# A change to a kernel

A Trainium2 kernel in Tile for eight cores. Each change is traced through the code before it is run; then its result is given, and at the end why.

## The inputs

From the reference program:

~~~python
kernel_name = 'mk_adj_resnorm_d2_adj_r2_981c21'
_drawn_inputs = setup_float32
def setup_float32(seed: int=0):
    np.random.seed(seed)
    _w = jnp.asarray
    def _rec_inputs():
        import jax
        import jax.numpy as jnp
        _gk = jax.random.key(0)
        x = -0.0002928 + 1 * jax.random.normal(jax.random.fold_in(_gk, 1), (4096, 256), jnp.float32)
        _a = jax.random.bernoulli(jax.random.fold_in(_gk, 2), 0.00195312, (4096, 4096))
        _a = jnp.logical_or(_a, jnp.eye(4096, dtype=bool))
        _af = _a.astype(jnp.float32)
        _af = _af * jax.random.uniform(jax.random.fold_in(_gk, 3), (4096, 4096), jnp.float32, 0.05, 1)
        adj = _af
        return (x, adj)
    x, adj = _rec_inputs()
    def _L0_gnn_setup():
        import jax, jax.numpy as jnp
        import numpy as np
        N_NODES = 4096
        DIM = 256
        key = jax.random.key(0)
        k1, k2, k3, k4 = jax.random.split(key, 4)
        x = jax.random.normal(k1, (N_NODES, DIM), dtype=jnp.float32)
        adj = jax.random.uniform(k2, (N_NODES, N_NODES), dtype=jnp.float32)
        bound = 1.0 / np.sqrt(DIM)
        W = jax.random.uniform(k3, (DIM, DIM), minval=-bound, maxval=bound, dtype=jnp.float32)
        b = jax.random.uniform(k4, (DIM,), minval=-bound, maxval=bound, dtype=jnp.float32)
        return {'x': x, 'adj': adj, 'W': W, 'b': b}
    _L0_gnn_all = _L0_gnn_setup()
    _L0_gnn_in = {k: v for k, v in _L0_gnn_all.items() if k in ('W', 'b')}
    del _L0_gnn_all
    def _L1_gnn_setup():
        import jax, jax.numpy as jnp
        import numpy as np
        N = 4096
        D = 256
        key = jax.random.key(0)
        ks = jax.random.split(key, 6)
        s = 1.0 / np.sqrt(D)
        return {'x': jax.random.normal(ks[0], (N, D), jnp.float32), 'spatial_encoding': jax.random.normal(ks[1], (N, N), jnp.float32), 'edge_encoding': jax.random.normal(ks[2], (N, N), jnp.float32), 'Wq': jax.random.normal(ks[3], (D, D), jnp.float32) * s, 'bq': jnp.zeros((D,), jnp.float32), 'Wk': jax.random.normal(ks[4], (D, D), jnp.float32) * s, 'bk': jnp.zeros((D,), jnp.float32), 'Wv': jax.random.normal(ks[5], (D, D), jnp.float32) * s, 'bv': jnp.zeros((D,), jnp.float32)}
    _L1_gnn_all = _L1_gnn_setup()
    _L1_gnn_in = {k: v for k, v in _L1_gnn_all.items() if k in ('Wq', 'bq', 'Wk', 'bk', 'Wv', 'bv')}
    del _L1_gnn_all
    return {'x': x, 'adj': adj, 'L0_gnn_W': _L0_gnn_in['W'], 'L0_gnn_b': _L0_gnn_in['b'], 'L1_gnn_Wq': _L1_gnn_in['Wq'], 'L1_gnn_bq': _L1_gnn_in['bq'], 'L1_gnn_Wk': _L1_gnn_in['Wk'], 'L1_gnn_bk': _L1_gnn_in['bk'], 'L1_gnn_Wv': _L1_gnn_in['Wv'], 'L1_gnn_bv': _L1_gnn_in['bv']}
def setup_float32(seed=0):
    import zlib
    import numpy as np
    out = dict(_drawn_inputs(seed))
    spreads = {'L1_gnn_bq': (0.0, 0.8), 'L1_gnn_bk': (0.0, 0.8), 'L1_gnn_bv': (0.0, 0.1)}
    factors = {}
    for name, (base, spread) in spreads.items():
        noise = np.random.default_rng([zlib.crc32(name.encode()), seed]).standard_normal(out[name].shape)
        drawn = base * np.exp(spread * noise) if base else spread * noise
        out[name] = jnp.asarray(drawn.astype(out[name].dtype))
    for name, factor in factors.items():
        out[name] = (out[name] * factor).astype(out[name].dtype)
    return out
def setup_inputs():
    return {k: jnp.asarray(v).astype(jnp.bfloat16) for k, v in setup_float32(0).items()}
~~~

## The kernel

This version passes the check below.

~~~python
from concourse import bass, mybir
from concourse.masks import make_identity
from concourse.replica_groups import get_cc_xor_peer_info
BF = mybir.dt.bfloat16
F32 = mybir.dt.float32
ACT = mybir.ActivationFunctionType
ALU = mybir.AluOpType
ET = mybir.EngineType
P = 128
N = 4096
D = 256
NC = 16
NB = 4
R = 8
ZLO = 1e-25
ZHI = 1e30
ALL_GOOD = 0x46000000
def input_shard_spec():
    return {}
def exact_max_pass(tc, cst, GX, GV, xs, ident, adj, out, big, accp, fp):
    nc = tc.nc
    xv = xs[:].rearrange("p c e d -> p (c e d)").rearrange("p (c n) -> p c n", c=2)
    xw = xv.rearrange("p c (a r h i e) -> p c h e a r i", a=4, r=R, h=2, i=32, e=2)
    for b in range(NB):
        for c in range(2):
            nc.vector.tensor_copy(
                xw[:, c, b // 2, b % 2],
                GX[b][:, :, c * P:(c + 1) * P].rearrange("p r (a i) -> p a r i", a=4))
    with tc.For_i(0, N, P) as n:
        an = fp.tile([P, N], BF, name="f_an")
        nc.gpsimd.dma_start(out=an[:], in_=adj[bass.ds(n, P), :])
        xt = fp.tile([P, 2, P], BF, name="f_xt")
        nc.vector.tensor_copy(xt[:], xv[:, :, bass.ds(n, P)])
        pq = big.tile([P, 2, P], F32, name="bg")
        for cd in range(2):
            for c in range(2):
                nc.tensor.matmul(pq[:, cd, :], cst["M"][:, c, cd * P:(cd + 1) * P], xt[:, c, :],
                                 start=(c == 0), stop=(c == 1))
        q = fp.tile([P, 2, P], BF, name="f_q")
        for cd in range(2):
            nc.scalar.activation(q[:, cd, :], pq[:, cd, :], ACT.Identity, bias=cst["cq"][:, cd:cd + 1])
        anv = an[:].rearrange("p (a r h i e) -> p r h e a i", a=4, r=R, h=2, i=32, e=2)
        sc = fp.tile([P, NB, R, P], F32, name="f_sc")
        for kb in range(NB):
            for r4 in range(0, R, 4):
                ps = big.tile([P, 4, P], F32, name="bg")
                for c in range(2):
                    nc.tensor.matmul(ps[:], q[:, c, :], GX[kb][:, r4:r4 + 4, c * P:(c + 1) * P],
                                     start=(c == 0), stop=(c == 1))
                for k in range(4):
                    nc.vector.tensor_tensor(
                        sc[:, kb, r4 + k, :].rearrange("p (a i) -> p a i", a=4),
                        ps[:, k, :].rearrange("p (a i) -> p a i", a=4),
                        anv[:, r4 + k, kb // 2, kb % 2], ALU.add)
        m = fp.tile([P, 1], F32, name="f_m")
        nc.vector.tensor_reduce(m[:], sc[:].rearrange("p b r i -> p (b r i)"), mybir.AxisListType.X, ALU.max)
        nc.vector.tensor_scalar(m[:], m[:], -2.0, None, ALU.mult)
        pr = an[:].rearrange("p (t i) -> p t i", i=P)
        nc.scalar.activation(pr, sc[:].rearrange("p b r i -> p (b r) i"), ACT.Exp, scale=2.0, bias=m[:])
        av = accp.tile([P, D + 1], F32, name="acc")
        for kb in range(NB):
            for r4 in range(0, R, 4):
                pp = big.tile([P, 4, P], BF, name="bg")
                for k in range(4):
                    nc.tensor.transpose(pp[:, k, :], pr[:, kb * R + r4 + k, :], ident[:])
                pt = fp.tile([P, 4, P], BF, name="f_pt")
                nc.vector.tensor_copy(pt[:], pp[:])
                for k in range(4):
                    nc.tensor.matmul(av[:], pt[:, k, :], GV[kb][:, r4 + k, 0:D + 1],
                                     start=(kb == 0 and r4 == 0 and k == 0),
                                     stop=(kb == NB - 1 and r4 == 4 and k == 3))
        px = big.tile([P, D], BF, name="bg")
        for c in range(2):
            nc.tensor.transpose(px[:, c * P:(c + 1) * P], xt[:, c, :], ident[:])
        h = fp.tile([P, D], F32, name="f_h")
        nc.vector.tensor_tensor(h[:], px[:], cst["bvb"][:], ALU.add)
        rz = fp.tile([P, 1], F32, name="f_rz")
        nc.vector.reciprocal(rz[:], av[:, D:D + 1])
        nc.vector.scalar_tensor_tensor(h[:], av[:, 0:D], rz[:], h[:], ALU.mult, ALU.add)
        st = fp.tile([P, 6], F32, name="f_st")
        nc.vector.bn_stats(st[:], h[:])
        mv = fp.tile([P, 2], F32, name="f_mv")
        nc.vector.bn_aggr(mv[:], st[:])
        rs = fp.tile([P, 1], F32, name="f_rs")
        nc.vector.tensor_scalar(rs[:], mv[:, 1:2], 1e-5, None, ALU.add)
        nc.gpsimd.tensor_tensor(rs[:], rs[:], cst["mhalf"][:], ALU.pow)
        o = fp.tile([P, D], BF, name="f_o")
        nc.vector.tensor_scalar(o[:], h[:], mv[:, 0:1], rs[:], ALU.subtract, ALU.mult)
        nc.gpsimd.dma_start(out=out[bass.ds(n, P), :], in_=o[:])
def kernel(tc, ins, outs):
    nc = tc.nc
    x, adj = ins["x"], ins["adj"]
    out = outs[0]
    pid = nc.vector.partition_id()
    with (
        tc.sbuf_pool(name="const", bufs=1) as cp,
        tc.sbuf_pool(name="work", bufs=4) as wp,
        tc.sbuf_pool(name="pt", bufs=5) as ptp,
        tc.sbuf_pool(name="fb", bufs=1) as fp,
        tc.psum_pool(name="big", bufs=4) as big,
        tc.psum_pool(name="acc", bufs=2) as acca,
        tc.psum_pool(name="accb", bufs=2) as accb,
    ):
        GX = [cp.tile([P, R, D], BF, name=f"GX{b}") for b in range(NB)]
        GV = [cp.tile([P, R, D + 2], BF, name=f"GV{b}") for b in range(NB)]
        O = [cp.tile([P, R, D], BF, name=f"O{b}") for b in range(NB)]
        F = cp.tile([P, R, 2 * NB], BF, name="F")
        fl = cp.tile([P, 2 * NB], BF, name="fl")
        rz4 = cp.tile([P, NB], F32, name="rz4")
        cst = {}
        with tc.collective(
            replica_groups=[list(range(8))],
            shared_outs=[t[:] for t in GX + GV + O + [F]],
            sems=3 * NB + 1,
        ) as cc, tc.manual_schedule(engines={ET.PE, ET.DVE, ET.Activation, ET.SP, ET.Pool}):
            xs = cp.tile([P, NC, 2, D], BF, name="xs")
            xr = x.rearrange("(a c p e) d -> a p c (e d)", a=4, c=NC, p=32, e=2)
            adr = adj.rearrange("(ai r h p e) (aj n) -> r h aj p e ai n", ai=4, r=R, h=2, p=32, e=2, aj=4)
            adrs = {}
            def my_adj(q):
                if q not in adrs:
                    adrs[q] = adr[bass.ds(q.partition_id(), 1)]
                return adrs[q]
            wl = {}
            ann = {}
            def load_adj(q, h, lo, n):
                t = cp.tile([P, 2, 4, n], BF, name=f"adjn{h}_{lo}")
                for a in range(4):
                    q[a % len(q)].dma_start(out=t[32 * a:32 * a + 32],
                                in_=my_adj(q[a % len(q)])[:, h, a, :, :, :, lo:lo + n].rearrange("o p e a n -> p (o e) a n"))
                ann[h, lo] = t
            def load_x(q, lo, hi):
                s = slice(lo, hi)
                for a in range(4):
                    q.dma_start(out=xs[32 * a:32 * a + 32, s].rearrange("p c e d -> p c (e d)"),
                                in_=xr[a][:, s])
            def load_w(q, k):
                t = cp.tile([P, 2, D], BF, name=k + "_n")
                q.dma_start(out=t[:], in_=ins[k].rearrange("(c p) d -> p c d", p=P))
                wl[k] = t
            sp, act, pool = nc.sync, nc.scalar, nc.gpsimd
            load_x(act, 0, 4)
            load_adj([sp, sp, sp, pool], 0, 0, 256)
            load_adj([sp, pool], 1, 0, 256)
            load_x(pool, 4, 8)
            load_adj([sp], 0, 256, 256)
            ident = cp.tile([P, P], BF, name="ident")
            make_identity(nc, ident[:])
            onesc = cp.tile([P, 1], BF, name="onesc")
            nc.gpsimd.memset(onesc[:], 1.0)
            sel = cp.tile([P, P], BF, name="sel")
            nc.gpsimd.memset(sel[:], 0.0)
            nc.gpsimd.memset(sel[0:1], 1.0)
            mhalf = cp.tile([P, 1], F32, name="mhalf")
            nc.gpsimd.memset(mhalf[:], -0.5)
            cst["mhalf"] = mhalf
            b0 = cp.tile([P, D], BF, name="b0")
            nc.gpsimd.memset(b0[:], 0.0)
            bv = cp.tile([P, D], BF, name="bv")
            nc.gpsimd.memset(bv[:], 0.0)
            bq = cp.tile([P, 2], BF, name="bq")
            load_x(pool, 8, 12)
            load_adj([sp], 0, 512, 256)
            load_x(pool, 12, 16)
            load_adj([sp], 0, 768, 256)
            load_w(sp, "L0_gnn_W")
            load_adj([pool, sp], 1, 256, 256)
            nc.gpsimd.dma_start(out=b0[0:1], in_=ins["L0_gnn_b"].rearrange("(o d) -> o d", o=1))
            load_adj([sp, pool], 1, 512, 256)
            load_w(pool, "L1_gnn_Wv")
            load_w(sp, "L1_gnn_Wq")
            load_w(pool, "L1_gnn_Wk")
            load_adj([sp, pool], 1, 768, 256)
            nc.gpsimd.dma_start(out=bv[0:1], in_=ins["L1_gnn_bv"].rearrange("(o d) -> o d", o=1))
            nc.gpsimd.dma_start(out=bq[:], in_=ins["L1_gnn_bq"].rearrange("(c p) -> p c", p=P))
            warm = cp.tile([P, 512], BF, name="warm")
            nc.vector.memset(warm[:], 0.0)
            pw = big.tile([P, 512], F32, name="bg")
            for _ in range(14):
                nc.tensor.matmul(pw[:], warm[:, 0:P], warm[:], start=True, stop=True)
            wu = cp.tile([P, 1], F32, name="wu")
            nc.scalar.activation(wu[:], warm[:, 0:1], ACT.Exp)
            def transpose_w(name, copy):
                w = wl[name]
                t = cp.tile([P, 2, D], BF, name=name + "_t")
                ps = big.tile([P, 2, D], BF, name="bg")
                for cd in range(2):
                    for cr in range(2):
                        nc.tensor.transpose(ps[:, cd, cr * P:(cr + 1) * P], w[:, cr, cd * P:(cd + 1) * P], ident[:])
                copy(t[:], ps[:])
                return t
            AT = cp.tile([P, NC, NB, P, 2], BF, name="AT")
            AT32 = AT[:].rearrange("p c b i e -> p c b (i e)").bitcast(F32)
            qT = cp.tile([P, 2, NB, P], BF, name="qT")
            x1b = cp.tile([P, NB, D], F32, name="x1b")
            x1s = {}
            def prep_w():
                cst["wt"] = transpose_w("L0_gnn_W", nc.vector.tensor_copy)
            def prep_wv():
                cst["wvt"] = transpose_w("L1_gnn_Wv", nc.scalar.copy)
            def prep_m():
                wq, wk = wl["L1_gnn_Wq"], wl["L1_gnn_Wk"]
                M = cp.tile([P, 2, D], BF, name="M")
                ps = big.tile([P, 2, D], F32, name="bg")
                for cd in range(2):
                    for ce in range(2):
                        nc.tensor.matmul(ps[:, cd, :], wq[:, ce, cd * P:(cd + 1) * P], wk[:, ce, :],
                                         start=(ce == 0), stop=(ce == 1))
                nc.scalar.activation(M[:], ps[:], ACT.Copy, scale=1.0 / 32.0)
                cst["M"] = M
            def prep_c():
                wk = wl["L1_gnn_Wk"]
                cq = cp.tile([P, 2], F32, name="cq")
                ps = big.tile([P, 2], F32, name="bg")
                for cd in range(2):
                    for ce in range(2):
                        nc.tensor.matmul(ps[:, cd:cd + 1], wk[:, ce, cd * P:(cd + 1) * P], bq[:, ce:ce + 1],
                                         start=(ce == 0), stop=(ce == 1))
                nc.scalar.activation(cq[:], ps[:], ACT.Copy, scale=1.0 / 32.0)
                cst["cq"] = cq
            def prep_bv():
                bvb = cp.tile([P, D], F32, name="bvb")
                ps = big.tile([P, D], F32, name="bg")
                nc.tensor.matmul(ps[:], sel[:], bv[:], start=True, stop=True)
                nc.scalar.copy(bvb[:], ps[:])
                cst["bvb"] = bvb
            def bn_stats(h):
                n = h.shape[1]
                sts = [wp.tile([P, 6], F32, name=f"st{k}") for k in range(n)]
                for k in range(n):
                    nc.vector.bn_stats(sts[k][:], h[:, k])
                return sts
            def bn_finish(sts):
                n = len(sts)
                mv = wp.tile([P, n, 2], F32, name="mv")
                rs = wp.tile([P, n], F32, name="rs")
                for k in range(n):
                    nc.vector.bn_aggr(mv[:, k], sts[k][:])
                nc.vector.tensor_scalar(rs[:], mv[:, :, 1], 1e-5, None, ALU.add)
                nc.gpsimd.tensor_tensor(rs[:], rs[:], mhalf[:].to_broadcast([P, n]), ALU.pow)
                return mv, rs
            def layernorm_apply(h, mv, rs, dst, k=0):
                nc.vector.tensor_scalar(dst, h, mv[:, k, 0:1], rs[:, k:k + 1], ALU.subtract, ALU.mult)
            def T(h, lo, n, c0=0, c1=None):
                for c in range(c0, c1 or n // 64, 2):
                    for e in range(2):
                        nc.vector.transpose(
                            out=AT32[:, lo // 64 + c:lo // 64 + c + 2, 2 * h + e, :].rearrange(
                                "p c (a j) -> p a c j", a=4),
                            in_=ann[h, lo][:, e, :, c * 64:c * 64 + 128].bitcast(F32).rearrange(
                                "p a (c j) -> p a c j", j=32))
            agg = {}
            def A(h, lo, hi):
                if lo == 0:
                    agg[h] = [(acca, accb)[h].tile([P, 2, P], F32, name="acc") for _ in range(2)]
                for c in range(lo, hi):
                    for e in range(2):
                        for d in range(2):
                            nc.tensor.matmul(agg[h][d][:], xs[:, c, e, d * P:(d + 1) * P],
                                             AT[:, c, 2 * h:2 * h + 2, :, e],
                                             start=(c == 0 and e == 0), stop=(c == NC - 1 and e == 1))
            def chain(h, psum, tag):
                st = {}
                def s1():
                    at = wp.tile([P, 2, 2, P], BF, name="aggt")
                    nc.scalar.copy(at[:, 0], agg[h][0][:])
                    nc.scalar.copy(at[:, 1], agg[h][1][:])
                    st["at"] = at
                def s2():
                    po = psum.tile([P, 2, D], F32, name=tag)
                    for e in range(2):
                        nc.tensor.matmul(po[:, e], sel[:], b0[:], start=True, stop=False)
                        for c in range(2):
                            nc.tensor.matmul(po[:, e], st["at"][:, c, e], cst["wt"][:, c, :],
                                             start=False, stop=(c == 1))
                    hh = wp.tile([P, 2, D], F32, name="h")
                    nc.vector.scalar_tensor_tensor(
                        hh[:].rearrange("p e d -> p (e d)"), po[:].rearrange("p e d -> p (e d)"), 0.0,
                        xs[:, bass.ds(pid * 2 + h, 1)].rearrange("p o e d -> p (o e d)"), ALU.max, ALU.add)
                    st["h"] = hh
                def s2b():
                    st["sts"] = bn_stats(st["h"])
                def s2c():
                    st["mv"], st["rs"] = bn_finish(st["sts"])
                def s3(e):
                    if e == 0:
                        x1s[h] = cp.tile([P, 2, D], BF, name=f"x1_{h}")
                        st["sx"] = cp.tile([P, 2, D], BF, name=f"sx{h}")
                    layernorm_apply(st["h"][:, e], st["mv"], st["rs"], x1s[h][:, e], e)
                def s4(e):
                    px = psum.tile([P, D], BF, name=tag)
                    for c in range(2):
                        nc.tensor.transpose(px[:, c * P:(c + 1) * P], x1s[h][:, e, c * P:(c + 1) * P], ident[:])
                    nc.scalar.copy(st["sx"][:, e], px[:])
                    exchange(GX[2 * h + e][:], st["sx"][:, e], 2 * h + e)
                def s5(e):
                    if e == 0:
                        st["sv"] = cp.tile([P, 2, D + 2], BF, name=f"sv{h}")
                        nc.gpsimd.memset(st["sv"][:, :, D:], 1.0)
                    pv = psum.tile([P, D], F32, name=tag)
                    for c in range(2):
                        nc.tensor.matmul(pv[:], st["sx"][:, e, c * P:(c + 1) * P], cst["wvt"][:, c, :],
                                         start=(c == 0), stop=(c == 1))
                    nc.scalar.copy(st["sv"][:, e, 0:D], pv[:])
                    exchange(GV[2 * h + e][:], st["sv"][:, e], NB + 2 * h + e)
                def s6():
                    pq = psum.tile([P, 2, 2, P], F32, name=tag)
                    for cd in range(2):
                        for c in range(2):
                            nc.tensor.matmul(pq[:, cd], cst["M"][:, c, cd * P:(cd + 1) * P],
                                             st["sx"][:, :, c * P:(c + 1) * P], start=(c == 0), stop=(c == 1))
                    for cd in range(2):
                        nc.scalar.activation(qT[:, cd, 2 * h:2 * h + 2, :], pq[:, cd], ACT.Identity,
                                             bias=cst["cq"][:, cd:cd + 1])
                return s1, (s2, s2b, s2c), s3, s4, s5, s6
            def exchange(dst, src, sem):
                cc.remote_dma_broadcast_einops(dst, src, remote_sem=cc.sems[sem], repeat="R p f -> S p R f")
                cc.wait_inc(cc.sems[sem], 16, acquire=[dst])
            def to_rank_0(qb, o):
                for arm in tc.SwitchCoreId([ET.Pool, ET.SP]):
                    r = arm.logical % R
                    peers = [get_cc_xor_peer_info(arm.logical - r + k, k, node_id_4=arm.node_id_4) for k in range(R)]
                    peer = peers[r]
                    cc.remote_dma(O[qb][:, r], o[:], remote_sem=cc.sems[2 * NB + qb], pid=peer.peer_pid,
                                  routing_id=peer.peer_routing_id, dma_engine_mask=peer.peer_dma_mask)
                    if r == 0:
                        cc.wait_inc(cc.sems[2 * NB + qb], sum(bin(p.peer_dma_mask).count("1") for p in peers),
                                    acquire=[O[qb][:]])
                        for p in range(0, P, 32):
                            nc.sync.dma_start(out=outr[p // 32, qb // 2, qb % 2], in_=O[qb][p:p + 32])
            def send_flags():
                nc.gpsimd.tensor_scalar(fl[:, 0:NB], rz4[:], 1.0 / ZHI, None, ALU.is_ge)
                nc.gpsimd.tensor_scalar(fl[:, NB:2 * NB], rz4[:], 1.0 / ZLO, None, ALU.is_le)
                exchange(F[:], fl[:], 3 * NB)
            def check_flags():
                cnt = big.tile([1, 2 * R * NB], F32, name="bg")
                nc.tensor.matmul(cnt[:], onesc[:], F[:].rearrange("p r t -> p (r t)"), start=True, stop=True)
                tot = cp.tile([1, 1], F32, name="tot")
                nc.vector.tensor_reduce(tot[:], cnt[:], mybir.AxisListType.X, ALU.add)
                cst["tot"] = tot
            acc = {}
            def attn_steps(q0, nq, blocks, first, last):
                per = 4 // nq
                groups = [(b, r) for b in blocks for r in range(0, R, per)]
                res = []
                for n, (b, r) in enumerate(groups):
                    st = {}
                    def S(b=b, r=r, st=st):
                        ps = big.tile([P, per, nq, P], F32, name="bg")
                        for k in range(per):
                            for c in range(2):
                                nc.tensor.matmul(ps[:, k], GX[b][:, r + k, c * P:(c + 1) * P], qT[:, c, q0:q0 + nq, :],
                                                 start=(c == 0), stop=(c == 1))
                        st["ps"] = ps
                    def E(b=b, r=r, st=st):
                        ps = st["ps"]
                        c0 = r * 2 + b // 2
                        nc.vector.tensor_tensor(ps[:], ps[:], AT[:, c0:c0 + per * 2 - 1:2, q0:q0 + nq, :, b % 2],
                                                ALU.add)
                        pt = ptp.tile([P, per, nq, P], BF, name="pt")
                        nc.scalar.activation(pt[:], ps[:], ACT.Exp, scale=2.0)
                        st["pt"] = pt
                    def V(b=b, r=r, st=st, n=n):
                        if first and n == 0:
                            for q in range(nq):
                                acc[q0 + q] = (acca, accb)[q0 // 2].tile([P, D + 1], F32, name="acc")
                        for k in range(per):
                            for q in range(nq):
                                nc.tensor.matmul(acc[q0 + q][:], st["pt"][:, k, q, :], GV[b][:, r + k, 0:D + 1],
                                                 start=(first and n == 0 and k == 0),
                                                 stop=(last and n == len(groups) - 1 and k == per - 1))
                    res.append((S, E, V))
                return res
            outr = out.rearrange("(a r h p e) d -> a h e p r d", a=4, r=R, h=2, p=32)
            def epilogue(qb):
                h = cp.tile([P, D], F32, name=f"ho{qb}")
                o = cp.tile([P, D], BF, name=f"o{qb}")
                rz = rz4[:, qb:qb + 1]
                rs = cp.tile([P, 1], F32, name=f"rs{qb}")
                st = cp.tile([P, 6], F32, name=f"st{qb}")
                mv = cp.tile([P, 2], F32, name=f"mv{qb}")
                def e1():
                    nc.vector.reciprocal(rz, acc[qb][:, D:D + 1])
                def e2():
                    nc.vector.scalar_tensor_tensor(h[:], acc[qb][:, 0:D], rz, x1b[:, qb, :], ALU.mult, ALU.add)
                def e3():
                    nc.vector.bn_stats(st[:], h[:])
                def e4():
                    nc.vector.bn_aggr(mv[:], st[:])
                def e5(fast=False):
                    nc.vector.tensor_scalar(rs[:], mv[:, 1:2], 1e-5, None, ALU.add)
                    nc.gpsimd.tensor_tensor(rs[:], rs[:], mhalf[:], ALU.pow)
                    if fast:
                        nc.vector.tensor_scalar(o[:, 0:D], h[:], mv[:, 0:1], rs[:], ALU.subtract, ALU.mult)
                    else:
                        nb = cp.tile([P, 1], F32, name=f"nb{qb}")
                        nc.vector.tensor_scalar(nb[:], mv[:, 0:1], -1.0, None, ALU.mult)
                        nc.gpsimd.tensor_tensor(nb[:], nb[:], rs[:], ALU.mult)
                        cst["apply"] = lambda: nc.scalar.activation(o[:, 0:D], h[:], ACT.Identity, scale=rs[:],
                                                                    bias=nb[:])
                def e6():
                    if "apply" in cst:
                        cst.pop("apply")()
                    to_rank_0(qb, o)
                return e1, e2, e3, e4, e5, e6
            c0, c1 = chain(0, big, "bg"), chain(1, accb, "acc")
            T(0, 0, 256)
            T(1, 0, 256)
            T(0, 256, 256)
            T(0, 512, 256)
            T(0, 768, 256)
            A(0, 0, 4)
            A(1, 0, 4)
            A(0, 4, 8)
            A(0, 8, 12)
            A(0, 12, 16)
            c0[0]()
            T(1, 256, 256, 0, 2)
            prep_w()
            T(1, 256, 256, 2, 4)
            A(1, 4, 5)
            T(1, 512, 256, 0, 2)
            for f in c0[1]:
                f()
            T(1, 512, 256, 2, 4)
            A(1, 5, 10)
            prep_wv()
            prep_m()
            c0[2](0)
            c0[2](1)
            c0[3](0)
            c0[3](1)
            prep_c()
            T(1, 768, 256)
            A(1, 10, 12)
            c0[4](0)
            c0[4](1)
            c0[5]()
            prep_bv()
            A(1, 12, 16)
            c1[0]()
            def xb():
                for b in range(NB):
                    nc.gpsimd.tensor_tensor(x1b[:, b, :], x1s[b // 2][:, b % 2], cst["bvb"][:], ALU.add)
            LA = 3
            lo, hi = (0, 1), (2, 3)
            p1 = attn_steps(0, 2, lo, True, False)
            p2 = attn_steps(2, 1, lo, True, False)
            p3 = attn_steps(3, 1, lo, True, False)
            p4 = attn_steps(0, 2, hi, False, True)
            p5 = attn_steps(2, 1, hi, False, True)
            p6 = attn_steps(3, 1, hi, False, True)
            steps = p1 + p2 + p4 + p5 + p3 + p6
            ep = [epilogue(b) for b in range(NB)]
            n4 = len(p1 + p2 + p4) + LA
            n5 = n4 + len(p5)
            pre, mid, post = {}, {}, {}
            def at(d, n, *fs):
                d.setdefault(n, []).extend(fs)
            at(post, 0, c1[1][0], c1[1][1])
            at(post, 1, c1[1][2])
            at(post, 2, lambda: c1[2](0), lambda: c1[2](1))
            at(mid, 5, lambda: c1[3](0), lambda: c1[3](1))
            at(mid, 7, c1[5])
            at(mid, 9, lambda: c1[4](0))
            at(mid, 10, lambda: c1[4](1), xb)
            nE = len(steps) - 1
            for qb, k in ((0, n4), (1, n4 + 2), (2, nE - 2)):
                e = ep[qb]
                at(post, k, e[0])
                at(post, min(k + 1, nE), e[1])
                at(post, min(k + 2, nE), e[2])
                at(post, min(k + 3, nE), e[3], e[4])
                at(pre if k + 5 <= nE else post, min(k + 5, nE), e[5])
            for n in range(len(steps) + LA):
                mm = [steps[n][0]] if n < len(steps) else []
                if n >= LA:
                    mm.insert(0 if n == len(p1) else len(mm), steps[n - LA][2])
                for f in pre.get(n, []) + mm + mid.get(n, []):
                    f()
                if n < len(steps):
                    steps[n][1]()
                for f in post.get(n, []):
                    f()
            ep[3][0]()
            send_flags()
            for f in ep[3][1:4]:
                f()
            ep[3][4](True)
            ep[3][5]()
            check_flags()
        good = nc.values_load(cst["tot"][:].bitcast(mybir.dt.int32))
        with tc.If(good != ALL_GOOD):
            exact_max_pass(tc, cst, GX, GV, xs, ident, adj, out, big, acca, fp)
~~~

## The check

Each version is built for the chip and then run in the instruction-level simulator with its race detector on. The run must end, and the outputs must be finite and agree with the reference within bounds. A version can fail by a data race, a semaphore race, a deadlock, NaN or inf, wrong values, a read of memory that it has not written, or a refusal by the build. The simulator fills memory that was never written with NaN and refuses most reads of bytes that still belong to an earlier tile. Tile gives a tile its slot at its first write; tiles of one tag take their slots in the order in which the code first writes them, while other ready work may be reordered; a deadlock over slots is found when the kernel is built.

## Change 1, to the kernel above

~~~diff
--- before.py
+++ after.py
@@ -12,8 +12,8 @@
 NC = 16
 NB = 4
 R = 8
-ZLO = 1e-25
-ZHI = 1e30
+ZLO = 1e-15
+ZHI = 1e15
 ALL_GOOD = 0x46000000
 def input_shard_spec():
     return {}
@@ -106,12 +106,11 @@
         O = [cp.tile([P, R, D], BF, name=f"O{b}") for b in range(NB)]
         F = cp.tile([P, R, 2 * NB], BF, name="F")
         fl = cp.tile([P, 2 * NB], BF, name="fl")
-        rz4 = cp.tile([P, NB], F32, name="rz4")
         cst = {}
         with tc.collective(
             replica_groups=[list(range(8))],
             shared_outs=[t[:] for t in GX + GV + O + [F]],
-            sems=3 * NB + 1,
+            sems=3 * NB + 2,
         ) as cc, tc.manual_schedule(engines={ET.PE, ET.DVE, ET.Activation, ET.SP, ET.Pool}):
             xs = cp.tile([P, NC, 2, D], BF, name="xs")
             xr = x.rearrange("(a c p e) d -> a p c (e d)", a=4, c=NC, p=32, e=2)
@@ -154,6 +153,8 @@
             mhalf = cp.tile([P, 1], F32, name="mhalf")
             nc.gpsimd.memset(mhalf[:], -0.5)
             cst["mhalf"] = mhalf
+            eps = cp.tile([P, 1], F32, name="eps")
+            nc.gpsimd.memset(eps[:], 1e-5)
             b0 = cp.tile([P, D], BF, name="b0")
             nc.gpsimd.memset(b0[:], 0.0)
             bv = cp.tile([P, D], BF, name="bv")
@@ -178,8 +179,7 @@
             pw = big.tile([P, 512], F32, name="bg")
             for _ in range(14):
                 nc.tensor.matmul(pw[:], warm[:, 0:P], warm[:], start=True, stop=True)
-            wu = cp.tile([P, 1], F32, name="wu")
-            nc.scalar.activation(wu[:], warm[:, 0:1], ACT.Exp)
+            nc.scalar.preload_act_table_set("natural_log_exp_and_others")
             def transpose_w(name, copy):
                 w = wl[name]
                 t = cp.tile([P, 2, D], BF, name=name + "_t")
@@ -230,14 +230,16 @@
                 for k in range(n):
                     nc.vector.bn_stats(sts[k][:], h[:, k])
                 return sts
+            def rsqrt(dst, var, e):
+                nc.scalar.activation(dst, var, ACT.Ln, bias=e)
+                nc.scalar.activation(dst, dst, ACT.Exp, scale=-0.5)
             def bn_finish(sts):
                 n = len(sts)
                 mv = wp.tile([P, n, 2], F32, name="mv")
                 rs = wp.tile([P, n], F32, name="rs")
                 for k in range(n):
                     nc.vector.bn_aggr(mv[:, k], sts[k][:])
-                nc.vector.tensor_scalar(rs[:], mv[:, :, 1], 1e-5, None, ALU.add)
-                nc.gpsimd.tensor_tensor(rs[:], rs[:], mhalf[:].to_broadcast([P, n]), ALU.pow)
+                rsqrt(rs[:], mv[:, :, 1], eps[:])
                 return mv, rs
             def layernorm_apply(h, mv, rs, dst, k=0):
                 nc.vector.tensor_scalar(dst, h, mv[:, k, 0:1], rs[:, k:k + 1], ALU.subtract, ALU.mult)
@@ -322,17 +324,16 @@
                     peers = [get_cc_xor_peer_info(arm.logical - r + k, k, node_id_4=arm.node_id_4) for k in range(R)]
                     peer = peers[r]
                     cc.remote_dma(O[qb][:, r], o[:], remote_sem=cc.sems[2 * NB + qb], pid=peer.peer_pid,
-                                  routing_id=peer.peer_routing_id, dma_engine_mask=peer.peer_dma_mask)
+                                  routing_id=peer.peer_routing_id, dma_engine_mask=peer.peer_dma_mask,
+                                  local_sem=cc.sems[3 * NB + 1])
+                    cc.wait_inc(cc.sems[3 * NB + 1], bin(peer.peer_dma_mask).count("1"), acquire_for_writing=[o[:]])
                     if r == 0:
                         cc.wait_inc(cc.sems[2 * NB + qb], sum(bin(p.peer_dma_mask).count("1") for p in peers),
                                     acquire=[O[qb][:]])
                         for p in range(0, P, 32):
                             nc.sync.dma_start(out=outr[p // 32, qb // 2, qb % 2], in_=O[qb][p:p + 32])
-            def send_flags():
-                nc.gpsimd.tensor_scalar(fl[:, 0:NB], rz4[:], 1.0 / ZHI, None, ALU.is_ge)
-                nc.gpsimd.tensor_scalar(fl[:, NB:2 * NB], rz4[:], 1.0 / ZLO, None, ALU.is_le)
+            def check_flags():
                 exchange(F[:], fl[:], 3 * NB)
-            def check_flags():
                 cnt = big.tile([1, 2 * R * NB], F32, name="bg")
                 nc.tensor.matmul(cnt[:], onesc[:], F[:].rearrange("p r t -> p (r t)"), start=True, stop=True)
                 tot = cp.tile([1, 1], F32, name="tot")
@@ -375,27 +376,28 @@
             def epilogue(qb):
                 h = cp.tile([P, D], F32, name=f"ho{qb}")
                 o = cp.tile([P, D], BF, name=f"o{qb}")
-                rz = rz4[:, qb:qb + 1]
-                rs = cp.tile([P, 1], F32, name=f"rs{qb}")
+                ez, rs = (cp.tile([P, 1], F32, name=f"{k}{qb}") for k in ("ez", "rs"))
                 st = cp.tile([P, 6], F32, name=f"st{qb}")
                 mv = cp.tile([P, 2], F32, name=f"mv{qb}")
                 def e1():
-                    nc.vector.reciprocal(rz, acc[qb][:, D:D + 1])
+                    z = acc[qb][:, D:D + 1]
+                    nc.vector.tensor_scalar(ez[:], z, z, 1e-5, ALU.mult, ALU.mult)
+                    nc.vector.tensor_scalar(fl[:, 2 * qb:2 * qb + 1], z, ZLO, None, ALU.is_ge)
+                    nc.vector.tensor_scalar(fl[:, 2 * qb + 1:2 * qb + 2], z, ZHI, None, ALU.is_le)
                 def e2():
-                    nc.vector.scalar_tensor_tensor(h[:], acc[qb][:, 0:D], rz, x1b[:, qb, :], ALU.mult, ALU.add)
+                    nc.vector.scalar_tensor_tensor(h[:], x1b[:, qb, :], acc[qb][:, D:D + 1], acc[qb][:, 0:D],
+                                                   ALU.mult, ALU.add)
                 def e3():
                     nc.vector.bn_stats(st[:], h[:])
                 def e4():
                     nc.vector.bn_aggr(mv[:], st[:])
                 def e5(fast=False):
-                    nc.vector.tensor_scalar(rs[:], mv[:, 1:2], 1e-5, None, ALU.add)
-                    nc.gpsimd.tensor_tensor(rs[:], rs[:], mhalf[:], ALU.pow)
+                    rsqrt(rs[:], mv[:, 1:2], ez[:])
                     if fast:
                         nc.vector.tensor_scalar(o[:, 0:D], h[:], mv[:, 0:1], rs[:], ALU.subtract, ALU.mult)
                     else:
                         nb = cp.tile([P, 1], F32, name=f"nb{qb}")
-                        nc.vector.tensor_scalar(nb[:], mv[:, 0:1], -1.0, None, ALU.mult)
-                        nc.gpsimd.tensor_tensor(nb[:], nb[:], rs[:], ALU.mult)
+                        nc.vector.tensor_scalar(nb[:], mv[:, 0:1], rs[:], -1.0, ALU.mult, ALU.mult)
                         cst["apply"] = lambda: nc.scalar.activation(o[:, 0:D], h[:], ACT.Identity, scale=rs[:],
                                                                     bias=nb[:])
                 def e6():
@@ -465,12 +467,12 @@
             at(mid, 9, lambda: c1[4](0))
             at(mid, 10, lambda: c1[4](1), xb)
             nE = len(steps) - 1
-            for qb, k in ((0, n4), (1, n4 + 2), (2, nE - 2)):
+            for qb, k in ((0, n4), (1, n4 + 2), (2, nE - 3)):
                 e = ep[qb]
                 at(post, k, e[0])
-                at(post, min(k + 1, nE), e[1])
-                at(post, min(k + 2, nE), e[2])
-                at(post, min(k + 3, nE), e[3], e[4])
+                at(post, k + 1, e[1])
+                at(post, k + 2, e[2])
+                at(post, k + 3, e[3], e[4])
                 at(pre if k + 5 <= nE else post, min(k + 5, nE), e[5])
             for n in range(len(steps) + LA):
                 mm = [steps[n][0]] if n < len(steps) else []
@@ -482,9 +484,7 @@
                     steps[n][1]()
                 for f in post.get(n, []):
                     f()
-            ep[3][0]()
-            send_flags()
-            for f in ep[3][1:4]:
+            for f in (ep[3][1], ep[3][0], ep[3][2], ep[3][3]):
                 f()
             ep[3][4](True)
             ep[3][5]()
~~~

### Trace

1. The hunks in order.
- `ZLO`, `ZHI`: now 1e-15 and 1e15.
- `rz4` is removed; `sems` goes from 13 to 14.
- `eps` [128,1] F32 is added, written by a Pool memset.
- The `wu` Exp is replaced by `preload_act_table_set("natural_log_exp_and_others")`.
- `rsqrt` (Ln, then Exp, on ScalarE) replaces add plus Pool pow in `bn_finish` and `e5`.
- `to_rank_0`: `local_sem=cc.sems[13]`, plus a `wait_inc` with `acquire_for_writing=[o[:]]`.
- `send_flags` is dissolved; `exchange(F, fl)` moves into `check_flags`.
- `e1` writes `ez` and two columns of `fl`; `e2` multiplies x1b by z; `nb` is one DVE instruction.
- Block 2's epilogue starts at `nE - 3`, and block 3 runs e2 before e1.

2. Algebra. The old h was acc/z + x1b. The new one is `x1b*z + acc`, which is z times the old h, with z taken from column D of `acc[qb]`. Its variance is z² times the old one. `ez` = z·z·1e-5, so Ln's argument is z²(var + 1e-5), and exp(-0.5·ln) gives 1/(z·sqrt(var+1e-5)). Then (h' − mean')·rs equals the old output. On the non-fast path nb = mean·rs·(−1), and Identity with scale rs and bias nb gives h·rs − mean·rs. The operands of `scalar_tensor_tensor` give (x1b·z) + acc, the wanted order. Values agree.

3. Range. At the flag limits z² lies in 1e-30 to 1e30, and `ez` in 1e-35 to 1e25. All are normal fp32. For these inputs the scores are of order one to a few (normalised rows, weights scaled by 1/16, exponent scale 2/32 overall, a query bias of spread 0.8), and 4096 terms put z near 1e4 to 1e6. Ln then sees about 1e8 to 1e12. Could the table's accuracy harm the result? The Trainium skill on ScalarE reports exp errors of at most 187 ULP, about 2e-5 relative, below bf16 rounding of `o`. It gives no figure for Ln; an absolute Ln error of 1e-4 would still move rs by only 5e-5.

4. Flags. For qb = 0 columns 0 and 1 are written, for qb = 3 columns 6 and 7. All 8 columns of `fl` are covered. The count is 128 partitions × 8 ranks × 8 columns = 8192 = 0x46000000 as fp32, so `ALL_GOOD` matches. The matmul width 2·R·NB = 64 is unchanged. `exchange(F[:], fl[:], 12)` now follows `ep[3][0]` in program order, so every column has its DVE writer before the broadcast reads it. Nothing still names `rz4`.

5. Operand legality in `e1` and `e2`. `tensor_scalar(ez, z, z, 1e-5)` has one PSUM tensor input and one PSUM pointer scalar. `scalar_tensor_tensor` has x1b in SBUF, a PSUM pointer, and `acc[0:D]` in PSUM. The skill's PSUM page allows one PSUM tensor input to VectorE and says pointer scalars do not count. Outputs are SBUF, and `fl`'s 2-byte columns are in SBUF, where narrow writes at 2-byte alignment are legal. `nb` uses a pointer `rs` and an immediate; both scalars need not be pointers.

6. ScalarE. `eps` is memset on Pool long before `c0[1]` runs `bn_finish`; Tile's tracking orders the read. The input `mv[:, :, 1]` is [128,2], as is `rs`. The Exp reads Ln's `rs` in place, a read after write through a tracked tile. Functions now used are Exp, Ln, Copy and Identity; the named set holds exp and ln with the cheap ones as filler. `warm` is still written by its memset and read by the matmuls. The definition of the preload method is not printed.

7. Schedule. Lengths are p1 8, p2 4, p4 8, p5 4, p3 4, p6 4, 32 steps in all, so nE = 31, n4 = 23, and V of step s runs at s + 3.
- Block 0: its last V (step 19) is at n = 22; e1 is post 23, e2 24, e3 25, e4 and e5 26, e6 pre 28.
- Block 1: 25, 26, 27, 28, and e6 pre 30.
- Block 2: its last V (step 23) is at n = 26; e1 is post 28, e2 29, e3 30, e4 and e5 31, e6 min(33, 31) = post 31, appended after e5.

Does removing the `min` drop a callback? The largest key is 31 and the loop reaches 34, so none.

8. `cst["apply"]`. Block 0 sets it at post 26 and pops it at pre 28; block 1 sets it at post 28, after that pop, and pops at pre 30; block 2 sets and pops at 31. Block 3 takes the fast path with the key absent. No overwrite.

9. Queues and slots. Could ScalarE's new waits form a cycle? In the epilogues `rsqrt` waits on DVE `bn_aggr` issued earlier; that waits on h, which needs V results already issued on TensorE. Nothing earlier on those queues needs the later Exp. Block 3's e2 and e1 both only read `acc[3]`, finished at n = 34. `acc` allocations are at the same points, and the epilogue's later reads of blocks 0 to 2 still lead to no new first write in those slots before the If. The If is traced after them.

10. Semaphore 13. Indices: GX 0–3, GV 4–7, O 8–11, F 12, local 13; 14 suffice. Four sends share it. Could send 1's increments meet send 0's wait? In each arm the send is followed by its own `wait_inc` for popcount(mask), before the next `to_rank_0`. If that wait runs where the sends are issued, only one send is ever outstanding, and the values are m, 2m, 3m, 4m for that core. If waits were merely registered against a later write of `o`, sends 0 and 1 could overlap. That placement is not printed. The count mirrors `remote_sem`, where each peer contributes the popcount of its mask, so the amount is consistent.

11. Could that wait hang? It depends only on the core's own send into `O`, which needs no action by the receiver. Rank 0's SP still waits on semaphores 8 to 11, unchanged. Moving the flag exchange after send 3 delays every core alike, and no send depends on F.

12. Removed waits. The Pool pow and its DVE handoffs go, and `mhalf` is still written for `exact_max_pass`. Space: `eps` and `ez` replace `wu` and `rz4`, a few small columns.

13. Weighing. Arithmetic, flags, order and operands all close. The riskiest new access is the reuse of semaphore 13 by four sends, closed on the printed lines by `cc.wait_inc(cc.sems[3 * NB + 1], ...)` directly after each send; a semaphore race is the residual risk. The forecast is a pass.

Verdict before the run: it passes the check (chance of passing: 70 in 100).

### Result

The version passed the check.

## Why change 1 passed

A near version failed with a semaphore race:

~~~text
concourse.bass_interp.WorkerRaceCondition: Worker process crashed during simulation: 1 (exit code 1), 2 (exit code 1), 4 (exit code 1), 6 (exit code 1), 7 (exit code 1)
Worker 1 raised bass_rust.SemaphoreRace: Pool (I-18803) clears semaphore 114:collective_13_88 from 64 to 0 but is not ordered after these increments of it, which may then land after it:
Pool (I-987) (incremented it to 16)
Pool (I-1862) (incremented it to 32)
Pool (I-2734) (incremented it to 48)
Pool (I-3588) (incremented it to 64)
(The other workers' errors are in this exception's `raised`, and on stderr.)
~~~

From that version to this one:

~~~diff
--- before.py
+++ after.py
@@ -327,4 +327,5 @@
                                   routing_id=peer.peer_routing_id, dma_engine_mask=peer.peer_dma_mask,
                                   local_sem=cc.sems[3 * NB + 1])
+                    cc.wait_inc(cc.sems[3 * NB + 1], bin(peer.peer_dma_mask).count("1"), acquire_for_writing=[o[:]])
                     if r == 0:
                         cc.wait_inc(cc.sems[2 * NB + qb], sum(bin(p.peer_dma_mask).count("1") for p in peers),
~~~

The easiest place to break was the new semaphore `cc.sems[3 * NB + 1]`, index 13, the last of the 14 that `sems=3 * NB + 2` makes. Each send in `to_rank_0` names it as `local_sem`, and the four blocks send once each.

The near version has those increments but not the `cc.wait_inc(cc.sems[3 * NB + 1], ...)` line. Its message shows what follows on worker 1: `collective_13_88` rises to 16, 32, 48 and 64, and the Pool clear from 64 to 0 "is not ordered after these increments". Nothing in the kernel had said that these counts were coming.

The rule, a settled fact of the tools, is that `wait_inc` only declares a count and executes nothing by default; every announced count is waited for at the end of the kernel. Here `acquire_for_writing=[o[:]]` would hold only later writes of `o`, and each `o{qb}` is written before its send and not again. So on worker 1 the line's effect is that final wait, which puts the clear after all the increments.

The declared amount, `bin(peer.peer_dma_mask).count("1")`, fits the 16 per send seen on worker 1; the mask's value is not printed, so that match is likely. The simulator pass does not settle the chip.

The trace in hindsight. The forecast was right, but step 13 gave the wrong mechanism, and step 10 had not settled it.

Step 10, which decided it, found the right line and left its placement open. The condition of its first branch, that the wait "runs where the sends are issued", does not hold on worker 1: the declaration holds no engine. On worker 1 its second branch is the true one, and sends may overlap. Step 13's closing of the risk by the line standing "directly after each send" fails likewise; the end-of-kernel wait closes it.

Step 3's exp errors of "at most 187 ULP" hold on the skill page for [-10, 10]. Its own Ln range, 1e8 to 1e12, gives Exp inputs of about -9.2 to -13.8, partly outside.

Step 3's size of z was an estimate; step 6 rested on an unprinted preload method. The pass shows that the method builds and that the outputs agree in the simulator. It does not measure z.

To carry over. When a change gives remote sends a new `local_sem`, check that a `wait_inc` announces each send's full count, because the wait at the kernel's end covers only announced counts and the semaphore is cleared there.
